# A change to a kernel

A Trainium2 kernel in Tile. Each change is traced through the code before it is run; then its result is given, and at the end why.

## The inputs

From the reference program:

~~~python
kernel_name = 'mk_adj_resnorm_d2_adj_512_c99611'
def setup_inputs(seed: int = 0):
    np.random.seed(seed)
    _w = jnp.asarray
    def _rec_inputs():
        import jax
        import jax.numpy as jnp
        _gk = jax.random.key(seed)
        x = -0.0002928 + 1 * jax.random.normal(jax.random.fold_in(_gk, 1), (128, 128, 512), jnp.float32)
        _a = jax.random.bernoulli(jax.random.fold_in(_gk, 2), 0.125, (128, 128, 128))
        adj = _a
        return x, adj
    x, adj = _rec_inputs()
    def _L0_gnn_setup():
        import jax, jax.numpy as jnp
        import numpy as np
        QUERY_DIM = 512
        HEADS = 4
        DIM_HEAD = 64
        INNER = HEADS * DIM_HEAD
        B, N = (4, 2048)
        key = jax.random.key(seed)
        ks = jax.random.split(key, 6)
        s = 1.0 / np.sqrt(QUERY_DIM)
        x = jax.random.normal(ks[0], (B, N, QUERY_DIM), dtype=jnp.float32)
        adjacency_mask = jax.random.randint(ks[1], (B, N, N), 0, 2) > 0
        Wq = jax.random.normal(ks[2], (QUERY_DIM, INNER), dtype=jnp.float32) * s
        Wk = jax.random.normal(ks[3], (QUERY_DIM, INNER), dtype=jnp.float32) * s
        Wv = jax.random.normal(ks[4], (QUERY_DIM, INNER), dtype=jnp.float32) * s
        Wo = jax.random.normal(ks[5], (INNER, QUERY_DIM), dtype=jnp.float32) * (1.0 / np.sqrt(INNER))
        bo = jnp.zeros((QUERY_DIM,), dtype=jnp.float32)
        return {'x': x, 'adjacency_mask': adjacency_mask, 'Wq': Wq, 'Wk': Wk, 'Wv': Wv, 'Wo': Wo, 'bo': bo}
    _L0_gnn_all = _L0_gnn_setup()
    _L0_gnn_in = {k: v for k, v in _L0_gnn_all.items() if k in ('Wq', 'Wk', 'Wv', 'Wo', 'bo', )}
    del _L0_gnn_all
    def _L1_gnn_setup():
        import jax, jax.numpy as jnp
        import numpy as np
        EMB = 512
        HEADS = 8
        HEAD_DIM = 64
        INNER = HEADS * HEAD_DIM
        B, S = (2, 2048)
        SCALE = HEAD_DIM ** (-0.5)
        MIN_SCORE = -1000000000.0
        LN_EPS = 1e-05
        key = jax.random.key(seed)
        ks = jax.random.split(key, 6)
        x = jax.random.normal(ks[0], (B, S, EMB), dtype=jnp.float32)
        graph_mask = jax.random.uniform(ks[1], (B, S, S)) < 0.05
        gamma = jnp.ones((EMB,), jnp.float32)
        beta = jnp.zeros((EMB,), jnp.float32)
        w_qkv = jax.random.normal(ks[2], (3 * INNER, EMB), jnp.float32) * EMB ** (-0.5)
        w_out = jax.random.normal(ks[3], (EMB, INNER), jnp.float32) * INNER ** (-0.5)
        b_out = jnp.zeros((EMB,), jnp.float32)
        return {'x': x, 'graph_mask': graph_mask, 'gamma': gamma, 'beta': beta, 'w_qkv': w_qkv, 'w_out': w_out, 'b_out': b_out}
    _L1_gnn_all = _L1_gnn_setup()
    _L1_gnn_in = {k: v for k, v in _L1_gnn_all.items() if k in ('gamma', 'beta', 'w_qkv', 'w_out', 'b_out', )}
    del _L1_gnn_all
    return {
        "x": x,
        "adj": adj,
        "L0_gnn_Wq": _L0_gnn_in["Wq"],
        "L0_gnn_Wk": _L0_gnn_in["Wk"],
        "L0_gnn_Wv": _L0_gnn_in["Wv"],
        "L0_gnn_Wo": _L0_gnn_in["Wo"],
        "L0_gnn_bo": _L0_gnn_in["bo"],
        "L1_gnn_gamma": _L1_gnn_in["gamma"],
        "L1_gnn_beta": _L1_gnn_in["beta"],
        "L1_gnn_w_qkv": _L1_gnn_in["w_qkv"],
        "L1_gnn_w_out": _L1_gnn_in["w_out"],
        "L1_gnn_b_out": _L1_gnn_in["b_out"],
    }
~~~

## The kernel

This version passes the check below.

~~~python
from contextlib import ExitStack
import numpy as np
import concourse.bass as bass
import concourse.tile as tile
from concourse import mybir
from concourse._compat import with_exitstack
from concourse.masks import make_identity
F32 = mybir.dt.float32
U8 = mybir.dt.uint8
AF = mybir.ActivationFunctionType
ALU = mybir.AluOpType
AX = mybir.AxisListType
PSUM = bass.MemoryType.PSUM
P = 128
D = 64
G = 2
EPS = 1e-5
NEG0 = -float(np.finfo(np.float32).max)
NEG1 = -1e9
SCALE = D ** -0.5
@with_exitstack
def kernel_body(ctx: ExitStack, tc: tile.TileContext, x, adj, wq, wk, wv, wo, bo,
                            gamma, beta, w_qkv, w_out, b_out, out):
    nc = tc.nc
    B, N, E = x.shape
    KC = E // P
    NG = B // G
    T = G * N
    INNER = (wq.shape[1], w_out.shape[1])
    HEADS = (INNER[0] // D, INNER[1] // D)
    const = ctx.enter_context(tc.tile_pool(name="const", bufs=1))
    one = ctx.enter_context(tc.tile_pool(name="one", bufs=1))
    two = ctx.enter_context(tc.tile_pool(name="two", bufs=2))
    three = ctx.enter_context(tc.tile_pool(name="three", bufs=3))
    six = ctx.enter_context(tc.tile_pool(name="six", bufs=6))
    dram = ctx.enter_context(tc.tile_pool(name="dram", bufs=2, space=bass.MemoryType.DRAM))
    ps_mm = ctx.enter_context(tc.tile_pool(name="ps_mm", bufs=4, space=PSUM))
    ps_st = ctx.enter_context(tc.tile_pool(name="ps_st", bufs=1, space=PSUM))
    ctx.enter_context(tc.manual_schedule())
    def mm_tile(name):
        return ps_mm.tile([P, 512], F32, tag="mm", name=name)
    later, latest = [], []
    def flush(what=later):
        while what:
            what.pop(0)()
    R, M = {}, {}
    spare = []
    def spare_rows(pool, tag, n):
        rows_n = pool.tile([P, n, E], F32, tag=tag, name=f"raw_{tag}_{len(spare)}")
        spare.extend(rows_n[:, i] for i in range(n))
    for i in range(4):
        spare_rows(six, "r", 2)
    for tag, n in (("qk1", 4), ("v1", 2), ("xT1", 2)):
        spare_rows(one, tag, n)
    def load(g):
        if g >= NG:
            return
        R[g] = six.tile([P, G, E], F32, tag="r", name=f"r_{g}")
        M[g] = six.tile([P, G, N], U8, tag="m", name=f"m_{g}")
        nc.sync.dma_start(R[g], x[g * G:(g + 1) * G].rearrange("b n e -> n b e"))
        nc.sync.dma_start(M[g], adj[g * G:(g + 1) * G].rearrange("b i j -> i b j"))
    R[0] = six.tile([P, G, E], F32, tag="r", name="r_0")
    M[0] = six.tile([P, G, N], U8, tag="m", name="m_0")
    for b in range(G):
        nc.sync.dma_start(R[0][:, b], x[b])
    ident = const.tile([P, P], F32, name="ident")
    make_identity(nc, ident)
    eye = const.tile([P, P], U8, name="eye")
    nc.vector.tensor_copy(eye, ident)
    mhalf = const.tile([P, 4], F32, name="mhalf")
    nc.gpsimd.memset(mhalf, -0.5)
    HF = INNER[0] // 2
    w0 = const.tile([P, KC, 2, 3, HF], F32, name="w0")
    ws0 = const.tile([P, 3, KC // 2, 3, HF], F32, name="ws0")
    for h in range(2):
        for i, w in enumerate((wq, wk, wv)):
            nc.sync.dma_start(w0[:, :, h, i, :], w[:, h * HF:(h + 1) * HF].rearrange("(c p) f -> p c f", p=P))
    nc.sync.dma_start(M[0], adj[:G].rearrange("b i j -> i b j"))
    load(1)
    wo0 = const.tile([P, INNER[0] // P, E], F32, name="wo0")
    nc.sync.dma_start(wo0, wo.rearrange("(c p) f -> p c f", p=P))
    bias0 = const.tile([P, E], F32, name="bias0")
    nc.sync.dma_start(bias0, bo[None, :].to_broadcast([P, E]))
    bias1 = const.tile([P, E], F32, name="bias1")
    w1 = const.tile([P, KC, 3 * INNER[1]], F32, name="w1")
    wo1 = const.tile([P, INNER[1] // P, E], F32, name="wo1")
    gb_raw = const.tile([2 * KC, P], F32, name="gb_raw")
    gb = const.tile([P, 2 * KC], F32, name="gb")
    setup = []
    def load_transposed(dst, src, name, scaled=0):
        rows, cols = src.shape
        raws = []
        for r in range(rows // P):
            raw = spare.pop(0)
            nc.sync.dma_start(raw, src[r * P:(r + 1) * P, :])
            raws.append(raw)
        def part(r):
            raw = raws[r]
            pt = mm_tile(f"{name}t_{r}")
            for c in range(cols // P):
                nc.tensor.transpose(pt[:, c * P:(c + 1) * P], raw[:, c * P:(c + 1) * P], ident)
            to = dst[:, :, r * P:(r + 1) * P]
            pt = pt.rearrange("p (c f) -> p c f", f=P)
            if r * P < scaled:
                nc.scalar.activation(to, pt, AF.Copy, scale=SCALE)
            elif r % 2:
                nc.scalar.copy(to, pt)
            else:
                nc.vector.tensor_copy(to, pt)
        setup.extend(lambda r=r: part(r) for r in range(rows // P))
    nc.sync.dma_start(gb_raw[:KC], gamma.rearrange("(c p) -> c p", p=P))
    nc.sync.dma_start(gb_raw[KC:], beta.rearrange("(c p) -> c p", p=P))
    def turn_gamma_beta():
        pt = mm_tile("gb_t")
        nc.tensor.transpose(pt[:, :2 * KC], gb_raw, ident[:2 * KC, :2 * KC])
        nc.vector.tensor_copy(gb, pt[:, :2 * KC])
    I1 = INNER[1]
    KH = KC // 2
    w1qk = w1[:, :, :2 * I1].rearrange("p c (t h f) -> p c t h f", t=2, h=2)
    w1v = w1[:, :, 2 * I1:].rearrange("p c (h f) -> p c h f", h=2)
    wsqk = const.tile([P, 3, KH, 2, I1 // 2], F32, name="wsqk")
    wsv = const.tile([P, 3, KH, I1 // 2], F32, name="wsv")
    def combine(eng, *sets):
        for n in range(4):
            for b11, b12, b21, b22, t2, t3, t4 in sets:
                o, a, b = ((b12, b12, b11), (t2, b22, b12), (t3, t2, b11), (t4, b21, t2))[n]
                eng.tensor_tensor(o, a, b, op=ALU.subtract)
    def weight_sums(w, ws):
        sets = []
        for c in range(KH):
            if w is w1qk:
                quarters = [w[:, d, :, h] for d in (c, KH + c) for h in range(2)]
            else:
                quarters = [w[:, d, h] for d in (c, KH + c) for h in range(2)]
            sets.append((*quarters, *(ws[:, i, c] for i in range(3))))
        combine(nc.vector, *sets)
    def weight_sums_0(eng, lo, hi):
        combine(eng, tuple(t.rearrange("p c t f -> p c (t f)") for t in (
            *(w0[:, c:c + KH, h, lo:hi] for c in (0, KH) for h in range(2)),
            *(ws0[:, i, :, lo:hi] for i in range(3)))))
    WSO = tuple(const.tile([P, 3, i // P // 2, E // 2], F32, name=f"wso{l}") for l, i in enumerate(INNER))
    def weight_sums_out(l):
        hk = INNER[l] // P // 2
        w = (wo0, wo1)[l]
        combine(nc.vector, (*(w[:, c:c + hk, h * E // 2:(h + 1) * E // 2] for c in (0, hk) for h in range(2)),
                            *(WSO[l][:, i] for i in range(3))))
    load_transposed(w1, w_qkv, "w_qkv", scaled=INNER[1])
    setup.append(turn_gamma_beta)
    load_transposed(wo1, w_out, "w_out")
    setup.append(setup.pop(-3))
    nc.sync.dma_start(bias1, b_out[None, :].to_broadcast([P, E]))
    WO = (wo0, wo1)
    RATIO, XT, QK, V, QKV = {}, {}, {}, {}, {}
    def put(t, name):
        scr = dram.tile(list(t.shape), F32, tag=name.split("_")[0], name=name)
        nc.sync.dma_start(scr, t)
        return scr
    def fetch(dst, scr):
        src = scr.rearrange("(a r) q x -> r q a x", r=32)
        for q in range(4):
            nc.sync.dma_start(dst[32 * q:32 * q + 32], src[:, q])
    SCR, RAW = {}, {}
    def turn(l, g):
        if not 0 <= g < NG:
            return
        t = one.tile([P, 4, G * KC * 32], F32, tag="turned", bufs=2, name=f"turned{l}_{g}")
        for b in range(G):
            nc.vector.transpose(t.rearrange("p a (b c i) -> p a b c i", b=G, c=KC)[:, :, b],
                                R[g][:, b].rearrange("p (c a i) -> p a c i", a=4, i=32))
        SCR[l] = put(t, f"scr{l}_{g}")
    def arrive(l, g):
        if not 0 <= g < NG:
            return
        RAW[l] = one.tile([P, 4, G, KC, 32], F32, tag="raw", name=f"raw{l}_{g}")
        fetch(RAW[l].rearrange("p a b c i -> p a (b c i)"), SCR[l])
    def transposed(g):
        xT = XT[0, g] = one.tile([P, KC, T], F32, tag="xT0", name=f"xT0_{g}")
        for b in range(G):
            pt = mm_tile(f"xt{g}_{b}")
            for c in range(KC):
                nc.tensor.transpose(pt[:, c * N:(c + 1) * N], R[g][:, b, c * P:(c + 1) * P], ident)
            (nc.scalar.copy, nc.vector.tensor_copy)[b](xT[:, :, b * N:(b + 1) * N],
                                                       pt.rearrange("p (c n) -> p c n", c=KC))
        if g > 0:
            sums(0, g)
    def in_order(g):
        if not 0 <= g < NG:
            return
        xT = XT[0, g] = one.tile([P, KC, T], F32, tag="xT0", name=f"xT0_{g}")
        for b in range(G):
            nc.scalar.copy(xT[:, :, b * N:(b + 1) * N].rearrange("p c (a j) -> p a c j", a=4),
                           RAW[0][:, :, b])
    def finish(g, half):
        if not 0 <= g < NG:
            return
        raw = RAW[1]
        if half == 0:
            XT[1, g] = one.tile([P, KC, T], F32, tag="xT1", name=f"xT1_{g}")
        xT = XT[1, g]
        for c in range(half * KH, (half + 1) * KH):
            nc.scalar.activation(xT[:, c, :].rearrange("p (b a j) -> p b a j", b=G, a=4),
                                 raw[:, :, :, c, :].rearrange("p a b j -> p b a j"),
                                 AF.Identity, bias=gb[:, KC + c:KC + c + 1], scale=gb[:, c:c + 1])
        if half == 1:
            sums(1, g)
    def finish_direct(g):
        xT = XT[1, g] = one.tile([P, KC, T], F32, tag="xT1", name=f"xT1_{g}")
        for b in range(G):
            pt = mm_tile(f"ht{g}_{b}")
            for c in range(KC):
                nc.tensor.transpose(pt[:, c * N:(c + 1) * N], R[g][:, b, c * P:(c + 1) * P], ident)
            for c in range(KC):
                o, i = xT[:, c, b * N:(b + 1) * N], pt[:, c * N:(c + 1) * N]
                scale, bias = gb[:, c:c + 1], gb[:, KC + c:KC + c + 1]
                if b == 0:
                    nc.scalar.activation(o, i, AF.Identity, bias=bias, scale=scale)
                else:
                    nc.vector.tensor_scalar(o, i, scale, bias, op0=ALU.mult, op1=ALU.add)
        sums(1, g)
    def sums(l, g):
        if not 0 <= g < NG:
            return
        xs = XS[l, g] = one.tile([P, 4, KH, N], F32, tag=f"xs{l}", name=f"xs{l}_{g}")
        halves_sums(xs, XT[l, g].rearrange("p (h c) (b n) -> p b h c n", h=2, b=2))
    def halves_sums(xs, a):
        s1, s2, s3, s4 = (xs[:, i] for i in range(4))
        for o, a0, a1, op in ((s1, a[:, 1, 0], a[:, 1, 1], ALU.add),
                              (s2, s1, a[:, 0, 0], ALU.subtract),
                              (s4, a[:, 0, 1], s2, ALU.subtract),
                              (s3, a[:, 0, 0], a[:, 1, 0], ALU.subtract)):
            nc.gpsimd.tensor_tensor(o, a0, a1, op=op)
    XS, ACC, EV = {}, {}, {}
    INTO = {1: ("a", True), 2: ("c", True), 6: ("a", False), 5: ("f", True), 7: ("a", False),
            4: ("a", False), 3: ("f", False)}
    def product(kind, g, i):
        if not 0 <= g < NG:
            return
        xT = XT[1, g].rearrange("p (h c) (b n) -> p b h c n", h=2, b=2)
        xs = XS[1, g]
        left = {1: xT[:, 0, 0], 2: xT[:, 0, 1], 3: xs[:, 3], 4: xT[:, 1, 1], 5: xs[:, 0],
                6: xs[:, 1], 7: xs[:, 2]}[i]
        w, ws = (w1qk, wsqk) if kind == "qk" else (w1v, wsv)
        def right(c):
            return {1: lambda: w[:, c, :, 0] if kind == "qk" else w[:, c, 0],
                    2: lambda: w[:, KH + c, :, 0] if kind == "qk" else w[:, KH + c, 0],
                    3: lambda: w[:, KH + c, :, 1] if kind == "qk" else w[:, KH + c, 1],
                    4: lambda: ws[:, 2, c], 5: lambda: w[:, c, :, 1] if kind == "qk" else w[:, c, 1],
                    6: lambda: ws[:, 0, c], 7: lambda: ws[:, 1, c]}[i]()
        which, first = INTO[i]
        if first and which == "c":
            ACC[kind, which] = mm_tile(f"{kind}{which}_{g}")
        elif first:
            ACC[kind, which] = ps_st.tile([P, 512], F32, tag=which, name=f"{kind}{which}_{g}")
        acc = ACC[kind, which]
        if kind == "qk":
            todo = [(acc[:, (t * 2 + j) * P:(t * 2 + j + 1) * P], right(c)[:, t, j * P:(j + 1) * P],
                     left[:, c], c) for t in range(2) for j in range(2) for c in range(KH)]
        else:
            todo = [(acc[:, :I1 // 2], left[:, c], right(c), c) for c in range(KH)]
        for n, (o, lhsT, rhs, c) in enumerate(todo):
            nc.tensor.matmul(o, lhsT, rhs, start=first and n == 0, stop=n == len(todo) - 1,
                             skip_group_check=True)
        taken(kind, g, i, acc)
    def taken(kind, g, i, acc):
        if i == 1:
            if kind == "qk":
                QK[1, g] = one.tile([P, 2 * I1 // P, T], F32, tag="qk1", name=f"qk1_{g}")
            else:
                V[1, g] = one.tile([P, G, I1], F32, tag="v1", name=f"v1_{g}")
        n = 512 if kind == "qk" else I1 // 2
        src = acc[:, :n]
        def whole(b, h):
            if kind == "qk":
                return QK[1, g].rearrange("p (t h j) n -> p t h j n", t=2, h=2)[:, :, h, :, b * N:(b + 1) * N]
            return V[1, g][:, b, h * n:(h + 1) * n]
        def like(ap, b, h):
            return ap.rearrange("p (t j n) -> p t j n", t=2, j=2) if kind == "qk" else ap
        if i in (1, 5, 6):
            e = one.tile([P, 512], F32, tag=f"e{i}", name=f"e{kind}{i}_{g}")[:, :n]
            EV[kind, i] = e
            nc.scalar.copy(e, src)
        elif i == 4:
            nc.scalar.copy(whole(1, 0), like(src, 1, 0))
        elif i in (2, 3, 7):
            b, h, e = {2: (0, 0, 1), 3: (0, 1, 6), 7: (1, 1, 5)}[i]
            nc.vector.tensor_add(whole(b, h), like(src, b, h), like(EV[kind, e], b, h))
    def product_0(g, *which):
        if not 0 <= g < NG:
            return
        xT = XT[0, g].rearrange("p (h c) (b n) -> p b h c n", h=2, b=2)
        xs = XS[0, g]
        for i in which:
            left = {1: xT[:, 0, 0], 2: xT[:, 0, 1], 3: xs[:, 3], 4: xT[:, 1, 1], 5: xs[:, 0],
                    6: xs[:, 1], 7: xs[:, 2]}[i]
            right = {1: w0[:, :KH, 0], 2: w0[:, KH:, 0], 3: w0[:, KH:, 1], 4: ws0[:, 2],
                     5: w0[:, :KH, 1], 6: ws0[:, 0], 7: ws0[:, 1]}[i]
            bank, first = INTO[i]
            if i == 1:
                QKV[g] = two.tile([P, G, 2, 3, P], F32, tag="qkv0", name=f"qkv0_{g}")
            if first and bank == "c":
                ACC[0, bank] = mm_tile(f"c0_{g}")
            elif first:
                ACC[0, bank] = ps_st.tile([P, 512], F32, tag=f"{bank}0", name=f"{bank}0_{g}")
            acc = ACC[0, bank]
            todo = [(t, c) for t in range(3) for c in range(KH)]
            for n, (t, c) in enumerate(todo):
                lhsT, rhs = (right[:, c, t], left[:, c]) if t < 2 else (left[:, c], right[:, c, t])
                nc.tensor.matmul(acc[:, t * P:(t + 1) * P], lhsT, rhs, start=first and n == 0,
                                 stop=n == len(todo) - 1, skip_group_check=True)
            src = acc[:, :3 * P]
            def whole(b, h):
                return QKV[g][:, b, h].rearrange("p t n -> p (t n)")
            if i in (1, 5, 6):
                EV[0, i] = one.tile([P, 512], F32, tag=f"e{i}", name=f"e0_{i}_{g}")[:, :3 * P]
                nc.scalar.copy(EV[0, i], src)
            elif i == 4:
                nc.scalar.copy(whole(1, 0), src)
            else:
                b, h, e = {2: (0, 0, 1), 3: (0, 1, 6), 7: (1, 1, 5)}[i]
                nc.vector.tensor_add(whole(b, h), src, EV[0, e])
    def plain_0(*what):
        xT = XT[0, 0]
        for kind, i in what:
            acc = mm_tile(f"plain_{kind}{i}")[:, :2 * P]
            for c in range(KC):
                lhsT, rhs = ((xT[:, c, i * N:(i + 1) * N], w0[:, c, :, 2]) if kind == 2 else
                             (w0[:, c, i, kind], xT[:, c]))
                nc.tensor.matmul(acc, lhsT, rhs, start=c == 0, stop=c == KC - 1)
            acc = acc.rearrange("p (x n) -> p x n", x=2)
            if kind == 0:
                nc.scalar.activation(QKV[0][:, :, i, 0], acc, AF.Copy, scale=SCALE)
            elif kind == 1:
                nc.vector.tensor_copy(QKV[0][:, :, i, 1], acc)
            else:
                nc.scalar.copy(QKV[0][:, i, :, 2], acc)
    def out_product(l, g, *which):
        if not 0 <= g < NG:
            return
        aT = AT[l, g]
        hk = INNER[l] // P // 2
        w, ws = WO[l], WSO[l]
        EH = E // 2
        for i in which:
            sums_at = {3: 3, 5: 0, 6: 1, 7: 2}
            left = (SO[l, g][:, sums_at[i]] if i in sums_at else
                    {1: aT[:, 0, :hk], 2: aT[:, 0, hk:], 4: aT[:, 1, hk:]}[i])
            right = {1: w[:, :hk, :EH], 2: w[:, hk:, :EH], 3: w[:, hk:, EH:], 4: ws[:, 2],
                     5: w[:, :hk, EH:], 6: ws[:, 0], 7: ws[:, 1]}[i]
            bank, first = INTO[i]
            if first and bank == "c":
                ACC["o", bank] = mm_tile(f"oc{l}_{g}")
            elif first:
                ACC["o", bank] = ps_st.tile([P, 512], F32, tag=(bank, f"{bank}0")[l == 1 or g >= NG - 2],
                                          name=f"o{bank}{l}_{g}")
            acc = ACC["o", bank][:, :EH]
            for c in range(hk):
                nc.tensor.matmul(acc, left[:, c], right[:, c], start=first and c == 0, stop=c == hk - 1,
                                 skip_group_check=True)
            b, h = {1: (0, 0), 2: (0, 0), 6: (0, 1), 3: (0, 1), 5: (1, 1), 7: (1, 1), 4: (1, 0)}[i]
            part = R[g][:, b, h * EH:(h + 1) * EH]
            nc.vector.tensor_add(part, acc, part)
    SM, TOTAL, NMAX, PT, AT, SO = {}, {}, {}, {}, {}, {}
    K0, K1 = HEADS[0] // 2, HEADS[1] // 2
    PARTS = (0, 1, 2)
    def group_of(s, part):
        g = s - (3 if part else 1)
        return g if 0 <= g < NG else None
    def scores(s):
        made = {}
        for part in PARTS:
            g = group_of(s, part)
            if g is None:
                continue
            if part == 1:
                ps = [ps_st.tile([P, 512], F32, tag=t, name=f"sc{part}_{g}_{t}") for t in ("a0", "f0")]
            else:
                ps = [mm_tile(f"sc{part}_{g}_{i}") for i in range(2)]
            ps = [x.rearrange("p (k n) -> p k n", n=N) for x in ps]
            if part == 0:
                for b in range(G):
                    for h in range(HEADS[0]):
                        r = slice((h % 2) * D, (h % 2 + 1) * D)
                        q_, k_ = (QKV[g][r, b, h // 2, i, :] for i in range(2))
                        nc.tensor.matmul(ps[h % 2][:, b * K0 + h // 2, :], q_, k_, start=True, stop=True)
            else:
                t = slice((part - 1) * N, part * N)
                for h in range(HEADS[1]):
                    r = slice((h % 2) * D, (h % 2 + 1) * D)
                    q_, k_ = (QK[1, g][r, i * K1 + h // 2, t] for i in range(2))
                    nc.tensor.matmul(ps[h % 2][:, h // 2, :], q_, k_, start=True, stop=True)
            made[part] = ps
        return made
    def with_self(g):
        if 0 <= g < NG:
            nc.vector.tensor_tensor(M[g], M[g], eye[:, None, :].to_broadcast([P, G, N]), op=ALU.max)
    def cleared(s, *parts):
        for part in parts:
            if group_of(s, part) is not None:
                sm = SM[part] = one.tile([P, 2, K1, N], F32, tag=f"sm{part}", name=f"sm{part}_{s}")
                nc.gpsimd.memset(sm, NEG1 if part else NEG0)
    def masked(made, s, *parts):
        for part in parts:
            g = group_of(s, part)
            if g is None:
                continue
            for i in range(2):
                if part == 0:
                    mask = M[g][:, :, None, :].to_broadcast([P, G, K0, N])
                    o, sc = (x.rearrange("p (b k) n -> p b k n", b=G) for x in (SM[0][:, i], made[0][i]))
                else:
                    mask = M[g][:, part - 1, None, :].to_broadcast([P, K1, N])
                    o, sc = SM[part][:, i], made[part][i]
                nc.vector.copy_predicated(o, mask, sc)
    def maxima(s, *parts):
        for part in parts:
            if group_of(s, part) is not None:
                NMAX[part] = one.tile([P, 2, K1], F32, tag=f"nmax{part}", name=f"nmax{part}_{s}")
                nc.vector.tensor_reduce(NMAX[part], SM[part], AX.X, ALU.max, negate=True)
                TOTAL[part] = one.tile([P, 2, K1], F32, tag=f"total{part}", name=f"total{part}_{s}")
    def exps(s, part, *halves):
        if group_of(s, part) is None:
            return
        sm, nmax, total = SM[part], NMAX[part], TOTAL[part]
        for i in halves:
            for k in range(K1):
                nc.scalar.activation(sm[:, i, k, :], sm[:, i, k, :], AF.Exp, bias=nmax[:, i, k:k + 1],
                                     accum_out=total[:, i, k:k + 1])
    def normalised(s, *parts):
        for part in parts:
            if group_of(s, part) is None:
                continue
            rec = one.tile([P, 2, K1], F32, tag=f"rec{part}", name=f"rec{part}_{s}")
            nc.vector.reciprocal(rec, TOTAL[part])
            nc.gpsimd.tensor_tensor(SM[part], SM[part], rec[:, :, :, None].to_broadcast([P, 2, K1, N]),
                                    op=ALU.mult)
    def turned_tile(s, part):
        pT = PT[group_of(s, part), part] = one.tile([P, 4, 2 * K1, 32], F32, tag=f"pT{part}",
                                                    name=f"pT{part}_{s}")
        return pT
    def blocks(s, *parts):
        for part in parts:
            if group_of(s, part) is not None:
                t = one.tile([P, 4, 2 * K1 * 32], F32, tag="turned", bufs=2, name=f"turnedp{part}_{s}")
                nc.vector.transpose(t.rearrange("p q (h r) -> p q h r", r=32),
                                    SM.pop(part).rearrange("p i k (q r) -> p q (i k) r", r=32))
                SCR["p", part] = put(t, f"scrp{part}_{s}")
    def probs_arrive(s, *parts):
        for part in parts:
            if group_of(s, part) is not None:
                fetch(turned_tile(s, part).rearrange("p a h i -> p a (h i)"), SCR.pop(("p", part)))
    def blocks_direct(s, *parts):
        for part in parts:
            if group_of(s, part) is None:
                continue
            sm, pT = SM.pop(part), turned_tile(s, part)
            for i in range(2):
                pt = mm_tile(f"pt{part}_{s}_{i}")
                for k in range(K1):
                    nc.tensor.transpose(pt[:, k * N:(k + 1) * N], sm[:, i, k, :], ident)
                (nc.scalar.copy, nc.vector.tensor_copy)[i](
                    pT[:, :, i * K1:(i + 1) * K1, :].rearrange("p a h r -> p h a r"),
                    pt.rearrange("p (h a r) -> p h a r", h=K1, a=4))
    def attend(s, *parts):
        for part in parts or PARTS:
            l = min(part, 1)
            g = s - (2, 4)[l]
            if not 0 <= g < NG:
                continue
            K = (K0, K1)[l]
            if part != 2:
                AT[l, g] = one.tile([P, G, K, N], F32, tag=f"aT{l}", name=f"aT{l}_{g}")
            pT = PT.pop((g, part))
            if part == 2:
                pm = mm_tile(f"av{part}_{g}")
            else:
                pm = ps_st.tile([P, 512], F32, tag="af"[part], name=f"av{part}_{g}")
            pm = pm.rearrange("p (k n) -> p k n", n=N)
            for b in range(G) if l == 0 else (part - 1,):
                for h in range(HEADS[l]):
                    i, kk = h % 2, h // 2
                    at = b * K0 + kk if l == 0 else kk
                    v = (QKV[g][:, b, kk, 2, i * D:(i + 1) * D] if l == 0
                         else V[1, g][:, b, h * D:(h + 1) * D])
                    nc.tensor.matmul(pm[i * D:(i + 1) * D, at, :].rearrange("p (a r) -> p a r", r=32), v,
                                     pT[:, :, i * K1 + at, :], start=True, stop=True)
            if l == 0:
                nc.scalar.copy(AT[l, g].rearrange("p b k n -> p (b k) n"), pm)
            else:
                nc.scalar.copy(AT[l, g][:, part - 1], pm)
    def out_sums(l, g):
        if not 0 <= g < NG:
            return
        K = HEADS[l] // 2
        so = SO[l, g] = one.tile([P, 4, K // 2, N], F32, tag=("so", "xs0")[l], name=f"so{l}_{g}")
        halves_sums(so, AT[l, g].rearrange("p b (h c) n -> p b h c n", h=2))
    def addend(l, g):
        if not 0 <= g < NG:
            return
        if l == 1:
            for b in range(G):
                nc.scalar.activation(R[g][:, b], R[g][:, b], AF.Copy, scale=RATIO[g][:, b:b + 1])
        nc.gpsimd.tensor_tensor(R[g], R[g], (bias0, bias1)[l][:, None, :].to_broadcast([P, G, E]),
                                op=ALU.add)
    MV = {}
    def stats(l, g, b):
        if not 0 <= g < NG:
            return
        if b == 0:
            MV[l, g] = two.tile([P, G, nc.vector.BN_AGGR_DIM], F32, tag="mv", name=f"mv{l}_{g}")
        st = three.tile([P, nc.vector.BN_STATS_DIM], F32, tag="st", name="st")
        nc.vector.bn_stats(st, R[g][:, b])
        nc.vector.bn_aggr(MV[l, g][:, b], st)
        if b == G - 1:
            roots(l, g)
    def power(l, g, var, n, plus, times=1.0):
        ve = two.tile([P, G], F32, tag=f"ve{n}", name=f"ve{l}{n}_{g}")
        nc.gpsimd.tensor_scalar(ve, var, times, plus, op0=ALU.mult, op1=ALU.add)
        root = two.tile([P, G], F32, tag=f"root{n}", name=f"root{l}{n}_{g}")
        nc.gpsimd.tensor_tensor(root, ve, mhalf[:, :G], op=ALU.pow)
        return ve, root
    def roots(l, g):
        mv = MV[l, g]
        if l == 0:
            ve1, root = power(l, g, mv[:, :, 1], 1, EPS * EPS, 1.0 + EPS)
        else:
            ve1, root = power(l, g, mv[:, :, 1], 1, EPS)
        shift = two.tile([P, G], F32, tag="shift", name=f"shift{l}_{g}")
        nc.gpsimd.tensor_tensor(shift, mv[:, :, 0], root, op=ALU.mult)
        nc.gpsimd.tensor_scalar_mul(shift, shift, -1.0)
        def ratios():
            ratio = RATIO[g] = three.tile([P, G], F32, tag="ratio", bufs=5, name=f"ratio_{g}")
            _, root0 = power(l, g, mv[:, :, 1], 0, EPS)
            nc.gpsimd.tensor_tensor(ratio, ve1, root, op=ALU.mult)
            nc.gpsimd.tensor_tensor(ratio, ratio, root0, op=ALU.mult)
        def norms():
            for b in range(G):
                nc.scalar.activation(R[g][:, b], R[g][:, b], AF.Identity, bias=shift[:, b:b + 1],
                                     scale=root[:, b:b + 1])
            if l == 1:
                nc.sync.dma_start(out[g * G:(g + 1) * G].rearrange("b n e -> n b e"), R[g])
        later.append(norms)
        if l == 0:
            latest.append(ratios)
    def whole_again():
        part = wo1[:, :K1 // 2, E // 2:]
        nc.vector.tensor_add(part, part, wo1[:, :K1 // 2, :E // 2])
    def out_plain(g, b, *steps):
        n = E // 2
        if 0 in steps:
            ACC["op", b] = ps_st.tile([P, 512], F32, tag=("a0", "f0")[b], name=f"op_{b}")
        acc = ACC["op", b]
        for i in steps:
            h = slice(i * n, (i + 1) * n)
            for c in range(K1):
                nc.tensor.matmul(acc[:, h], AT[1, g][:, b, c], wo1[:, c, h], start=i == 0 and c == 0,
                                 stop=c == K1 - 1, skip_group_check=True)
    def norm_plain(g, b):
        row = R[g][:, b]
        n = E // 2
        acc = ACC["op", b]
        st = two.tile([P, 2, nc.vector.BN_STATS_DIM], F32, tag="st_last", name=f"st_last{b}")
        for i in range(2):
            h = slice(i * n, (i + 1) * n)
            nc.vector.tensor_add(row[:, h], acc[:, h], row[:, h])
            nc.vector.bn_stats(st[:, i], row[:, h])
        mv = two.tile([P, nc.vector.BN_AGGR_DIM], F32, tag="mv", name=f"mv_last{b}")
        nc.vector.bn_aggr(mv, st)
        ve, root = (two.tile([P, 1], F32, tag=t, name=f"{t}_last{b}") for t in ("ve1", "root1"))
        nc.gpsimd.tensor_scalar(ve, mv[:, 1:2], 1.0, EPS, op0=ALU.mult, op1=ALU.add)
        nc.gpsimd.tensor_tensor(root, ve, mhalf[:, :1], op=ALU.pow)
        nc.vector.tensor_scalar(row, row, mv[:, 0:1], root, op0=ALU.subtract, op1=ALU.mult)
        nc.sync.dma_start(out[g * G + b], row)
    def v(g, *which):
        for i in which:
            product("v", g, i)
    def qk(g, *which):
        for i in which:
            product("qk", g, i)
    def prepare(n):
        for _ in range(min(n, len(setup))):
            setup.pop(0)()
    def opening():
        QKV[0] = two.tile([P, G, 2, 3, P], F32, tag="qkv0", name="qkv0_0")
        cleared(1, 0)
        transposed(0)
        plain_0((0, 0), (1, 0), (0, 1), (1, 1), (2, 0))
        for h in range(2):
            nc.scalar.activation(w0[:, :, h, 0, :], w0[:, :, h, 0, :], AF.Copy, scale=SCALE)
        weight_sums_0(nc.gpsimd, 0, 2)
        made = scores(1)
        plain_0((2, 1))
        masked(made, 1, 0)
        maxima(1, 0)
        transposed(1)
        weight_sums_0(nc.vector, 2, 3)
        exps(1, 0, 0)
        product_0(1, 1, 2)
        exps(1, 0, 1)
        prepare(2)
        load(2)
        normalised(1, 0)
        product_0(1, 6, 5)
        prepare(2)
        weight_sums_out(0)
        addend(0, 0)
        product_0(1, 7)
        blocks_direct(1, 0)
        cleared(2, 0)
        prepare(2)
        product_0(1, 3)
        prepare(4)
        product_0(1, 4)
        transposed(2)
    def step(s):
        direct = s in (2, 3)
        made = scores(s)
        load(s + 1)
        if s > 2:
            in_order(s)
            sums(0, s)
        masked(made, s, 0, 1, 2)
        attend(s)
        maxima(s, 0)
        if s > 3:
            maxima(s, 1)
        out_sums(0, s - 2)
        exps(s, 0, 0)
        product_0(s, 1)
        exps(s, 0, 1)
        out_product(0, s - 2, 1, 2, 5)
        if s == 3:
            maxima(s, 1)
        maxima(s, 2)
        product_0(s, 2)
        normalised(s, 0)
        out_product(0, s - 2, 6, 3)
        exps(s, 1, 0)
        stats(0, s - 2, 0)
        product_0(s, 6)
        exps(s, 1, 1)
        out_product(0, s - 2, 7)
        product_0(s, 5)
        out_product(0, s - 2, 4)
        stats(0, s - 2, 1)
        exps(s, 2, 0)
        product_0(s, 7)
        exps(s, 2, 1)
        normalised(s, 1)
        product_0(s, 3)
        blocks(s, 0)
        flush()
        product_0(s, 4)
        if direct:
            prepare(len(setup) - (s == 2))
        else:
            turn(1, s - 2)
        out_sums(1, s - 4)
        v(s - 3, 1, 2)
        out_product(1, s - 4, 1)
        if not direct:
            arrive(1, s - 2)
        blocks(s, 1)
        probs_arrive(s, 0)
        v(s - 3, 6, 5)
        out_product(1, s - 4, 2)
        normalised(s, 2)
        v(s - 3, 7, 3)
        turn(0, s + 1)
        v(s - 3, 4)
        flush(latest)
        cleared(s + 1, 0, 1)
        if direct:
            finish_direct(s - 2)
        else:
            finish(s - 2, 0)
        if s == 2:
            weight_sums(w1qk, wsqk)
            prepare(1)
        out_product(1, s - 4, 6, 5)
        if not direct:
            finish(s - 2, 1)
        out_product(1, s - 4, 7, 3, 4)
        blocks(s, 2)
        probs_arrive(s, 1)
        stats(1, s - 4, 0)
        stats(1, s - 4, 1)
        arrive(0, s + 1)
        probs_arrive(s, 2)
        cleared(s + 1, 2)
        addend(0, s - 1)
        with_self(s - 2)
        qk(s - 2, 1, 2, 6)
        flush()
        qk(s - 2, 5)
        addend(1, s - 3)
        qk(s - 2, 7, 3, 4)
        if s == 2:
            weight_sums(w1v, wsv)
        if s == 3:
            weight_sums_out(1)
    def closing(s):
        made = scores(s)
        masked(made, s, 0, 1, 2)
        attend(s)
        out_sums(0, s - 2)
        out_sums(1, s - 4)
        maxima(s, 0, 1)
        v(s - 3, 1, 2)
        exps(s, 0, 0)
        out_product(0, s - 2, 1)
        v(s - 3, 6)
        exps(s, 0, 1)
        out_product(0, s - 2, 2, 5)
        maxima(s, 2)
        v(s - 3, 5)
        exps(s, 1, 0)
        out_product(0, s - 2, 6, 3)
        normalised(s, 0)
        v(s - 3, 7)
        exps(s, 1, 1)
        out_product(0, s - 2, 7)
        stats(0, s - 2, 0)
        v(s - 3, 3)
        out_product(0, s - 2, 4)
        stats(0, s - 2, 1)
        v(s - 3, 4)
        out_product(1, s - 4, 1, 2)
        flush()
        exps(s, 2, 0)
        normalised(s, 1)
        blocks(s, 0)
        out_product(1, s - 4, 6, 5)
        finish_direct(s - 2)
        exps(s, 2, 1)
        flush(latest)
        out_product(1, s - 4, 7, 3, 4)
        blocks(s, 1)
        normalised(s, 2)
        probs_arrive(s, 0, 1)
        stats(1, s - 4, 0)
        stats(1, s - 4, 1)
        qk(s - 2, 1)
        cleared(s + 1, 0, 1)
        blocks(s, 2)
        probs_arrive(s, 2)
        cleared(s + 1, 2)
        addend(0, s - 1)
        addend(1, s - 3)
        with_self(s - 2)
        qk(s - 2, 2, 6)
        flush()
        qk(s - 2, 5, 7, 3, 4)
    def last():
        s = NG + 2
        made = scores(s)
        masked(made, s, 1)
        maxima(s, 1)
        attend(s)
        exps(s, 1, 0)
        masked(made, s, 2)
        maxima(s, 2)
        v(s - 3, 1)
        exps(s, 1, 1)
        out_product(1, s - 4, 1, 2)
        exps(s, 2, 0, 1)
        out_sums(1, s - 4)
        normalised(s, 1)
        v(s - 3, 2, 6)
        addend(1, s - 3)
        v(s - 3, 5)
        out_product(1, s - 4, 6, 5)
        whole_again()
        normalised(s, 2)
        v(s - 3, 7)
        blocks_direct(s, 1)
        v(s - 3, 3)
        out_product(1, s - 4, 7, 3)
        stats(1, s - 4, 0)
        out_product(1, s - 4, 4)
        v(s - 3, 4)
        attend(s + 1, 1)
        stats(1, s - 4, 1)
        blocks_direct(s, 2)
        flush()
        out_plain(NG - 1, 0, 0)
        attend(s + 1, 2)
        out_plain(NG - 1, 0, 1)
        norm_plain(NG - 1, 0)
        out_plain(NG - 1, 1, 0, 1)
        norm_plain(NG - 1, 1)
    opening()
    for s in range(2, NG):
        step(s)
    closing(NG)
    closing(NG + 1)
    last()
_INS = ['x', 'adj', 'L0_gnn_Wq', 'L0_gnn_Wk', 'L0_gnn_Wv', 'L0_gnn_Wo', 'L0_gnn_bo', 'L1_gnn_gamma',
        'L1_gnn_beta', 'L1_gnn_w_qkv', 'L1_gnn_w_out', 'L1_gnn_b_out']
_OUTS = [((128, 128, 512), 'float32')]
def kernel(**inputs):
    import numpy as _np
    import concourse.bacc as _bacc
    import concourse.tile as _tile
    from concourse import mybir as _mybir
    from concourse.bass_utils import run_bass_kernel_spmd as _run
    nc = _bacc.Bacc("TRN2", target_bir_lowering=False, num_devices=1)
    arrays, args = {}, []
    for name in _INS:
        a = _np.ascontiguousarray(inputs[name])
        arrays[f"in_{name}_dram"] = a
        args.append(nc.dram_tensor(f"in_{name}_dram", a.shape, _mybir.dt.from_np(a.dtype), kind="ExternalInput").ap())
    for i, (shape, dtype) in enumerate(_OUTS):
        dt = _mybir.dt.from_np(_np.dtype(dtype))
        args.append(nc.dram_tensor(f"out_{i}_dram", shape, dt, kind="ExternalOutput").ap())
    with _tile.TileContext(nc) as tc:
        kernel_body(tc, *args)
    r = _run(nc, [arrays], core_ids=[0])
    got = tuple(r.results[0][f"out_{i}_dram"] for i in range(len(_OUTS)))
    return got[0]
~~~

## The check

Each version is built for the chip and then run in the instruction-level simulator with its race detector on. The run must end, and the outputs must be finite and agree with the reference within bounds. A version can fail by a data race, a semaphore race, a deadlock, NaN or inf, wrong values, a read of memory that it has not written, or a refusal by the build. The simulator fills memory that was never written with NaN and refuses most reads of bytes that still belong to an earlier tile. Tile gives a tile its slot at its first write; tiles of one tag take their slots in the order in which the code first writes them, while other ready work may be reordered; a deadlock over slots is found when the kernel is built.

## Change 1, to the kernel above

~~~diff
--- before.py
+++ after.py
@@ -125,15 +125,15 @@
             for b11, b12, b21, b22, t2, t3, t4 in sets:
                 o, a, b = ((b12, b12, b11), (t2, b22, b12), (t3, t2, b11), (t4, b21, t2))[n]
                 eng.tensor_tensor(o, a, b, op=ALU.subtract)
-    def weight_sums(w, ws):
+    def weight_sums(eng, w, ws, *cs):
         sets = []
-        for c in range(KH):
+        for c in cs:
             if w is w1qk:
                 quarters = [w[:, d, :, h] for d in (c, KH + c) for h in range(2)]
             else:
                 quarters = [w[:, d, h] for d in (c, KH + c) for h in range(2)]
             sets.append((*quarters, *(ws[:, i, c] for i in range(3))))
-        combine(nc.vector, *sets)
+        combine(eng, *sets)
     def weight_sums_0(eng, lo, hi):
         combine(eng, tuple(t.rearrange("p c t f -> p c (t f)") for t in (
             *(w0[:, c:c + KH, h, lo:hi] for c in (0, KH) for h in range(2)),
@@ -203,7 +203,7 @@
                                  AF.Identity, bias=gb[:, KC + c:KC + c + 1], scale=gb[:, c:c + 1])
         if half == 1:
             sums(1, g)
-    def finish_direct(g):
+    def finish_direct(g, summed=True):
         xT = XT[1, g] = one.tile([P, KC, T], F32, tag="xT1", name=f"xT1_{g}")
         for b in range(G):
             pt = mm_tile(f"ht{g}_{b}")
@@ -216,7 +216,8 @@
                     nc.scalar.activation(o, i, AF.Identity, bias=bias, scale=scale)
                 else:
                     nc.vector.tensor_scalar(o, i, scale, bias, op0=ALU.mult, op1=ALU.add)
-        sums(1, g)
+        if summed:
+            sums(1, g)
     def sums(l, g):
         if not 0 <= g < NG:
             return
@@ -554,21 +555,28 @@
             for c in range(K1):
                 nc.tensor.matmul(acc[:, h], AT[1, g][:, b, c], wo1[:, c, h], start=i == 0 and c == 0,
                                  stop=c == K1 - 1, skip_group_check=True)
+    LAST = {}
+    def stats_plain(g, b, i):
+        row = R[g][:, b]
+        n = E // 2
+        h = slice(i * n, (i + 1) * n)
+        if i == 0:
+            LAST["st", b] = two.tile([P, 2, nc.vector.BN_STATS_DIM], F32, tag="st_last", name=f"st_last{b}")
+        st = LAST["st", b]
+        nc.vector.tensor_add(row[:, h], ACC["op", b][:, h], row[:, h])
+        nc.vector.bn_stats(st[:, i], row[:, h])
+        if i == 0:
+            return
+        mv = LAST["mv", b] = two.tile([P, nc.vector.BN_AGGR_DIM], F32, tag="mv", name=f"mv_last{b}")
+        nc.vector.bn_aggr(mv, st)
+        ve, root = (two.tile([P, 1], F32, tag=t, name=f"{t}_last{b}") for t in ("ve1", "root1"))
+        LAST["root", b] = root
+        nc.gpsimd.tensor_scalar(ve, mv[:, 1:2], 1.0, EPS, op0=ALU.mult, op1=ALU.add)
+        nc.gpsimd.tensor_tensor(root, ve, mhalf[:, :1], op=ALU.pow)
     def norm_plain(g, b):
         row = R[g][:, b]
-        n = E // 2
-        acc = ACC["op", b]
-        st = two.tile([P, 2, nc.vector.BN_STATS_DIM], F32, tag="st_last", name=f"st_last{b}")
-        for i in range(2):
-            h = slice(i * n, (i + 1) * n)
-            nc.vector.tensor_add(row[:, h], acc[:, h], row[:, h])
-            nc.vector.bn_stats(st[:, i], row[:, h])
-        mv = two.tile([P, nc.vector.BN_AGGR_DIM], F32, tag="mv", name=f"mv_last{b}")
-        nc.vector.bn_aggr(mv, st)
-        ve, root = (two.tile([P, 1], F32, tag=t, name=f"{t}_last{b}") for t in ("ve1", "root1"))
-        nc.gpsimd.tensor_scalar(ve, mv[:, 1:2], 1.0, EPS, op0=ALU.mult, op1=ALU.add)
-        nc.gpsimd.tensor_tensor(root, ve, mhalf[:, :1], op=ALU.pow)
-        nc.vector.tensor_scalar(row, row, mv[:, 0:1], root, op0=ALU.subtract, op1=ALU.mult)
+        nc.vector.tensor_scalar(row, row, LAST["mv", b][:, 0:1], LAST["root", b], op0=ALU.subtract,
+                                op1=ALU.mult)
         nc.sync.dma_start(out[g * G + b], row)
     def v(g, *which):
         for i in which:
@@ -608,7 +616,9 @@
         cleared(2, 0)
         prepare(2)
         product_0(1, 3)
-        prepare(4)
+        prepare(2)
+        weight_sums(nc.gpsimd, w1qk, wsqk, 0)
+        prepare(2)
         product_0(1, 4)
         transposed(2)
     def step(s):
@@ -627,11 +637,14 @@
         exps(s, 0, 0)
         product_0(s, 1)
         exps(s, 0, 1)
+        if s == 3:
+            product_0(s, 2)
         out_product(0, s - 2, 1, 2, 5)
         if s == 3:
             maxima(s, 1)
         maxima(s, 2)
-        product_0(s, 2)
+        if s != 3:
+            product_0(s, 2)
         normalised(s, 0)
         out_product(0, s - 2, 6, 3)
         exps(s, 1, 0)
@@ -674,7 +687,7 @@
         else:
             finish(s - 2, 0)
         if s == 2:
-            weight_sums(w1qk, wsqk)
+            weight_sums(nc.vector, w1qk, wsqk, 1)
             prepare(1)
         out_product(1, s - 4, 6, 5)
         if not direct:
@@ -695,7 +708,7 @@
         addend(1, s - 3)
         qk(s - 2, 7, 3, 4)
         if s == 2:
-            weight_sums(w1v, wsv)
+            weight_sums(nc.vector, w1v, wsv, 0, 1)
         if s == 3:
             weight_sums_out(1)
     def closing(s):
@@ -720,22 +733,23 @@
         exps(s, 1, 1)
         out_product(0, s - 2, 7)
         stats(0, s - 2, 0)
+        exps(s, 2, 0)
         v(s - 3, 3)
         out_product(0, s - 2, 4)
         stats(0, s - 2, 1)
         v(s - 3, 4)
         out_product(1, s - 4, 1, 2)
         flush()
-        exps(s, 2, 0)
+        exps(s, 2, 1)
         normalised(s, 1)
         blocks(s, 0)
         out_product(1, s - 4, 6, 5)
-        finish_direct(s - 2)
-        exps(s, 2, 1)
+        finish_direct(s - 2, False)
+        normalised(s, 2)
+        sums(1, s - 2)
         flush(latest)
         out_product(1, s - 4, 7, 3, 4)
         blocks(s, 1)
-        normalised(s, 2)
         probs_arrive(s, 0, 1)
         stats(1, s - 4, 0)
         stats(1, s - 4, 1)
@@ -762,10 +776,11 @@
         v(s - 3, 1)
         exps(s, 1, 1)
         out_product(1, s - 4, 1, 2)
-        exps(s, 2, 0, 1)
+        exps(s, 2, 0)
         out_sums(1, s - 4)
         normalised(s, 1)
         v(s - 3, 2, 6)
+        exps(s, 2, 1)
         addend(1, s - 3)
         v(s - 3, 5)
         out_product(1, s - 4, 6, 5)
@@ -785,8 +800,12 @@
         out_plain(NG - 1, 0, 0)
         attend(s + 1, 2)
         out_plain(NG - 1, 0, 1)
+        stats_plain(NG - 1, 0, 0)
+        stats_plain(NG - 1, 0, 1)
+        out_plain(NG - 1, 1, 0, 1)
+        stats_plain(NG - 1, 1, 0)
         norm_plain(NG - 1, 0)
-        out_plain(NG - 1, 1, 0, 1)
+        stats_plain(NG - 1, 1, 1)
         norm_plain(NG - 1, 1)
     opening()
     for s in range(2, NG):
~~~

### Trace

1. Hunks in order.
- `weight_sums` gains an engine and a list of `c`; it touches `w1`, `wsqk`, `wsv`.
- `finish_direct(g, summed=True)` makes `sums(1, g)` optional (`xs1`).
- `norm_plain` is split into `stats_plain` and `norm_plain`; tags `st_last`, `mv`, `ve1`, `root1`, PSUM tags `a0`/`f0`, dict `LAST`.
- `opening`: `prepare(4)` becomes 2 + `weight_sums(nc.gpsimd, w1qk, wsqk, 0)` + 2.
- `step`: at s=3, `product_0(s, 2)` goes ahead of `out_product(0, s-2, 1, 2, 5)`; at s=2 the qk sums cover only c=1, and the v sums 0 and 1.
- `closing`: `exps(s,2,·)`, `normalised(s,2)` and `sums(1, s-2)` move.
- `last`: `exps(s,2,1)` is delayed and the tail calls are regrouped.

2. Are the qk columns of `w1` complete when the early sums read them? `w_qkv` has 1536 rows, hence parts 0..11; then gamma/beta; then four `w_out` parts, with `setup.append(setup.pop(-3))` moving `w_out` part 1 to the end, 17 entries in all. Opening runs 2, 2, 2, then 2: parts 0..7. Part r writes `dst[:, :, r * P:(r + 1) * P]`, all four chunks, so columns 0..1023 are written. `w1qk` is exactly `w1[:, :, :2 * I1]` = columns 0..1023. Complete, with nothing to spare.

3. Does anything read or rewrite those columns in between? The first subtraction is in place: b12 = b12 - b11, on `w[:, 0, :, 1]`. Parts 8..11 write columns 1024 and up. The first qk product is `qk(0, ...)` late in step 2, after the c=1 sums. Chunk 0 is combined once (opening), chunk 1 once (s=2); the quarters of c=0 are chunks 0 and 2, those of c=1 chunks 1 and 3. No double subtraction, no omission. `w is w1qk` still sees the same object, and `ws[:, i, c]` is [128, 2, 256], matching `w[:, d, :, h]`.

4. Are the operands legal on GpSimd? All are fp32 in SBUF `const` tiles; the three-way dependence t2 → t3, t4 is within equal partitions and Tile adds the waits. The Trainium skill (GPSIMD Engine Reference) warns of stale reads only where a different core wrote the partitions; here each core reads its own. Legal.

5. Can the new GpSimd work block the queue for ever? It waits on copies of parts 6 and 7, whose transposes precede it on PE and whose raw rows are in the fourth `r` spare tile, loaded at the start. What follows on GpSimd is `sums(0, 2)` in `transposed(2)`. PE's `product_0(1, 4)` uses `ws0[:, 2]`, made long before. There is no edge back. The number prepared in opening is 10 both before and after, so `prepare(len(setup) - 1)` leaves the same single entry, and the releases of `v1` and `xT1` are unaltered.

6. Step s=3, reordered `product_0(3, 2)`. Its accumulator is `mm_tile`; `scores(3)` first wrote four mm tiles, freed by `masked`, already queued on Vector. `QKV[3]` and `EV[0, 1]` come from `product_0(s, 1)` just ahead. `out_product` 1, 2 and 5 use tag `a`, an mm tile and tag `f`; product 1 holds `a0`. Could `oc0_1` starve behind `c0_3`? Four mm slots exist and each is freed by a Vector instruction (`masked` or an add) that depends on nothing later. `maxima(s, 1)` and `maxima(s, 2)` follow on Vector and need only masked scores. Product 6 continues `a0` later, with `start` false, as before; the c bank is used by product 2 only. No cycle.

7. Closing. `exps(s, 2, 0)` now precedes `v(s-3, 3)`; `maxima(s, 2)` has run, so `NMAX[2]` and `TOTAL[2]` exist. `exps(s, 2, 1)` precedes `normalised(s, 1)`. Does `normalised(s, 2)` read both halves of the totals? Halves 0 and 1 are both issued before it: `reciprocal(rec, TOTAL[part])` is covered. `blocks(s, 2)` still follows.

8. `finish_direct(s-2, False)` then `sums(1, s-2)`: the last readers of the old `xs1` and `xT1` are the `v(s-3, ...)` products, all issued before. The new `xs1` has its first reader in `qk(s-2, 6)`, well after `sums`. For s=NG+1 the group is NG-1, in range; `last` reads that `xs1` in `v(NG-1, ...)`. In steps 2 and 3 the default keeps `sums`.
The `so1` tile sharing tag `xs0` is not moved.

9. `last`: `exps(s,2,0)`, `out_sums`, `normalised(s,1)`, `v 2, 6`, `exps(s,2,1)`, then `normalised(s,2)` after `whole_again`. On ACT the copy into `e6` stands ahead of the second half of the exponentials and waits for PE product 6 only. PE product 6 needs `ws`, `xs1` and bank `a`, not part 2's probabilities. Both halves land before the reciprocal.

10. The tail. Is a PSUM bank read while PE writes it? `out_plain(NG-1, 0, 0)` and `(…, 0, 1)` fill `op_0` in `a0`; both precede `stats_plain(NG-1, 0, 0)`. `op_1` is in `f0`, another bank, filled by both steps before `stats_plain(NG-1, 1, 0)`. Such same-bank pairs, a PE write and a Vector read of one tile, are ordered by Tile anyway.

11. Names and slots there. `LAST["st", b]` is set at i=0 and read at i=1; `LAST["mv", b]` and `LAST["root", b]` are set at i=1. `norm_plain(0)` comes after `stats_plain(0, 1)`, and `norm_plain(1)` after `stats_plain(1, 1)`. `st_last` has two slots for two tiles. `mv`, `ve1` and `root1` have two each; `mv_last1` is first written after `norm_plain(0)` is issued, and earlier holders were read by `roots` and by norms that `flush()` emitted before `out_plain`. Halves of `row` are both added before `bn_aggr`. The same arithmetic results, and the two DMAs write different `out` rows.

12. Weighing. The riskiest access is the early GpSimd subtraction over `w1qk`, one part short of being wrong; the four `prepare(2)` calls before it, eight parts, close it. The moved softmax pieces keep maxima → exps → reciprocal, and the tail keeps producers ahead of consumers. No slot cycle appears. The forecast is that the version passes.

Verdict before the run: it passes the check (chance of passing: 93 in 100).

### Result

The version passed the check. It also gave the right result on a Trainium2 chip.

## Why change 1 passed

A near version read memory that it had not written, or went out of bounds:

~~~text
RuntimeError: Attempt to read data for sbuf tensor w1_118 (id: 25) accessed memory that's partially uninitialized
~~~

From that version to this one:

~~~diff
--- before.py
+++ after.py
@@ -616,7 +616,8 @@
         cleared(2, 0)
         prepare(2)
+        product_0(1, 3)
+        prepare(2)
         weight_sums(nc.gpsimd, w1qk, wsqk, 0)
-        product_0(1, 3)
-        prepare(4)
+        prepare(2)
         product_0(1, 4)
         transposed(2)
~~~

The change can break most easily at `weight_sums(nc.gpsimd, w1qk, wsqk, 0)`, which now runs in `opening()` while `w1` is still being filled. Its first subtraction reads `w[:, 0, :, 1]`, which is columns 256..511 and 768..1023 of chunk 0. Each of the first twelve setup entries writes 128 columns of `w1` (`dst[:, :, r * P:(r + 1) * P]`), so columns 0..1023 need parts 0..7. The three earlier `prepare(2)` calls give parts 0..5. The fourth, after `product_0(1, 3)`, gives parts 6 and 7, which are columns 768..1023. Tile then orders the GpSimd read after those copies.

The near version called the sums after only three `prepare(2)`. Columns 256..511 were written and 768..1023 were not, which fits "sbuf tensor w1_118" being "partially uninitialized". The message names no instruction, so taking that first subtraction as the reader is likely, not proved. The rule comes from the message and the code: Tile orders a read behind writes already issued, but cannot supply a write that the code issues later.

Later parts of `w1` touch only columns from 1024 up. Chunk pair 1 is combined once, at s=2, before the first `qk` product.

The trace in hindsight. The forecast was right. Step 2 decided it: eight parts cover exactly the columns of `w1qk`, and steps 3 and 12 add single combination and name this read as the riskiest. Step 9 is false in "waits for PE product 6 only": tag `e6` has one buffer, so the copy also waits until the Vector add of `qk(NG-1, 3)` has read the previous holder. That add is issued in the last `closing`, so no cycle follows. The recounts of 17 setup entries, 10 prepared in opening and four mm tiles in `scores(3)` hold. The pass settles the slot doubts of steps 5, 6 and 11 for this build. No step rested on left-out lines.

To carry over. In work on a tile filled piece by piece that is moved earlier, count the pieces issued before the new call and compare the columns they write with every column the moved instructions read.
